# A change to a kernel

A Trainium2 kernel in raw Bass. Each change is traced through the code before it is run; then its result is given, and at the end why.

## The inputs

From the reference program:

~~~python
kernel_name = 'mk_gnn_resnorm_d4_gnn_r32_586bf6'
~~~

The reference program's inputs, by name, type and shape:

~~~text
x: float32 [3125, 128]
src: int32 [53125]
dst: int32 [53125]
edge_attr_128: float32 [53125, 128]
L0_gnn_eps1: float32 []
L0_gnn_w1a: float32 [128, 128]
L0_gnn_b1a: float32 [128]
L0_gnn_g1: float32 [128]
L0_gnn_bt1: float32 [128]
L0_gnn_w1b: float32 [128, 128]
L0_gnn_b1b: float32 [128]
L0_gnn_eps2: float32 []
L0_gnn_w2a: float32 [128, 128]
L0_gnn_b2a: float32 [128]
L0_gnn_g2: float32 [128]
L0_gnn_bt2: float32 [128]
L0_gnn_w2b: float32 [128, 128]
L0_gnn_b2b: float32 [128]
L1_gnn_msg_W1: float32 [384, 128]
L1_gnn_msg_b1: float32 [128]
L1_gnn_msg_W2: float32 [128, 128]
L1_gnn_msg_b2: float32 [128]
L1_gnn_upd_W1: float32 [256, 128]
L1_gnn_upd_b1: float32 [128]
L1_gnn_upd_W2: float32 [128, 128]
L1_gnn_upd_b2: float32 [128]
L1_gnn_ln_gamma: float32 [128]
L1_gnn_ln_beta: float32 [128]
L2_gnn_W1: float32 [3, 256, 256]
L2_gnn_b1: float32 [3, 256]
L2_gnn_gamma: float32 [3, 256]
L2_gnn_beta: float32 [3, 256]
L2_gnn_W2: float32 [3, 128, 256]
L2_gnn_b2: float32 [3, 128]
L3_gnn_W1: float32 [128, 128]
L3_gnn_b1: float32 [128]
L3_gnn_W2: float32 [128, 128]
L3_gnn_b2: float32 [128]
~~~

## The kernel

This version passes the check below. Parts that the changes do not touch are left out, as marked.

~~~python
from contextlib import ExitStack
import concourse.bass as bass
from concourse import mybir
F32 = mybir.dt.float32
I32 = mybir.dt.int32
ALU = mybir.AluOpType
ACT = mybir.ActivationFunctionType
AX = mybir.AxisListType
D = 128
N_NODES = 3125
N_TILES = -(-N_NODES // D)
NP = N_TILES * D
N_EDGES = 53125
GC = 4
GE = GC * D
NG = -(-N_EDGES // GE)
# ... lines 17 to 23 stand in the diff
WEIGHTS, _at = {}, 0
for _n, _w in ([("w1a", 1), ("w1b", 1), ("w2a", 1), ("w2b", 1), ("msg_xs", 1), ("msg_xd", 1), ("msg_e", 1),
                ("msg_2", 1), ("upd_x", 1), ("upd_a", 1), ("upd_2", 1), ("sage1", 1), ("sage2", 1)]
               + [(f"{k}{l}", w) for l in range(N_LAYERS2) for k, w in
                  (("eh", 2), ("ee", 2), ("eo_lo", 1), ("eo_hi", 1))]):
    WEIGHTS[_n] = (_at, _w * D)
    _at += _w * D
W_COLS = _at
COLS = ["b1a", "g1", "bt1", "b1b", "b2a", "g2", "bt2", "b2b", "upd_b1", "upd_b2", "sage_b1", "sage_b2"] + [
    f"{k}{l}{h}" for l in range(N_LAYERS2) for k in ("b", "g", "bt") for h in (0, 1)]
ROWS = ["msg_b1", "msg_b2", "ln_g", "ln_b"] + [f"eo_b{l}" for l in range(N_LAYERS2)]
class Count:
    def __init__(self, sem, by=1):
        self.sem, self.by, self.n = sem, by, 0
    def mark(self, ins):
        ins.then_inc(self.sem, self.by)
        self.n += self.by
        return (self.sem, self.n)
    def now(self):
        return (self.sem, self.n)
def wait(eng, *marks):
    for sem, value in marks:
        eng.wait_ge(sem, value)
def hold(eng, *marks):
    for mark in marks:
        wait(eng, mark)
        eng.nop(nofuse=True)
def build(nc, x_n, x_t, e_t, src_g, dst_g, dst_p, weights, cols, rows, eps, out, stop_at=None):
    pe, dve, act, pool, sp = nc.tensor, nc.vector, nc.scalar, nc.gpsimd, nc.sync
    with ExitStack() as ctx:
        def sb(name, shape, dt=F32):
            return ctx.enter_context(nc.sbuf_tensor(name, shape, dt))
        def sem(name):
            return ctx.enter_context(nc.semaphore(name))
        def dram(name, shape):
            return nc.dram_tensor(name, shape, F32, kind="Internal").ap()
        w_all = sb("w_all", [D, W_COLS])
        col_all = sb("col_all", [D, len(COLS)])
        row_all = sb("row_all", [D, len(ROWS) * D])
        eps_sb = sb("eps_sb", [D, 2])
        ident = sb("ident", [D, D])
        ones = sb("ones", [D, D])
        eps_c = sb("eps_c", [D, 1])
        node_no = sb("node_no", [D, NP])
        node_no_i = sb("node_no_i", [D, WIN], I32)
        dst_i = sb("dst_i", [D, NG * GC], I32)
        dst_rel = sb("dst_rel", [D, NG * GC])
        w0_i = sb("w0_i", [1, NG], I32)
        any_wide = sb("any_wide", [1, 1], I32)
        small = sb("small", [D, 64])
        diag = sb("diag", [D, D])
        xT = sb("xT", [D, NP])
        xN = sb("xN", [D, N_TILES, D])
        acc = sb("acc", [D, 2, NP])
        deg = sb("deg", [1, NP])
# ... lines 79 to 90 stand in the diff
        chan = sb("chan", [D, 32])
        banks = ctx.enter_context(nc.psum_tensor("banks", [D, 4, 512], F32))
        acc_ps = ctx.enter_context(nc.psum_tensor("acc_ps", [D, 2, 512], F32))
        st_ps = ctx.enter_context(nc.psum_tensor("st_ps", [D, 512], F32))
        x_ps = ctx.enter_context(nc.psum_tensor("x_ps", [D, 512], F32))
        tab0 = dram("tab0", [NP, D])
        tabs = dram("tabs", [NP, D])
        tabd = dram("tabd", [NP, D])
        tab2 = dram("tab2", [NP, 2 * D])
        pre_dram = dram("pre_dram", [NG, D, GC * 2 * D])
        v_done, a_done, p_done, g_done = (Count(sem(s)) for s in ("v_done", "a_done", "p_done", "g_done"))
        loaded = Count(sem("loaded"), 16)
# ... lines 103 to 118 stand in the diff
        oh_x, mm_x, add_x = (Count(sem(s)) for s in ("oh_x", "mm_x", "add_x"))
        def W(name, a=0, b=None):
            at, width = WEIGHTS[name]
            return w_all[:, at + a:at + (width if b is None else b)]
        def col(name):
            i = COLS.index(name)
            return col_all[:, i:i + 1]
# ... lines 126 to 140 stand in the diff
        g_done.mark(pool.memset(eps_c[:, :], EPS))
        z = g_done.mark(pool.memset(ident[:, :], 0.0))
        wait(pool, z)
        consts = g_done.mark(pool.affine_select(out=ident[:, :], in_=ident[:, :], compare_op=ALU.not_equal, fill=1.0,
                                                base=0, pattern=[[-1, D]], channel_multiplier=1))
        wait(dve, consts)
        t = v_done.mark(dve.tensor_copy(node_no[:, 0:WIN], node_no_i[:, :]))
        for k in range(1, N_WIN):
            wait(dve, t)
# ... lines 150 to 156 stand in the diff
        t = v_done.mark(dve.tensor_scalar(big, dst_rel[:, :], 0.0, 2.0 * NP, ALU.is_lt, ALU.mult))
        wait(dve, t)
        t = v_done.mark(dve.tensor_tensor(big, big, dst_rel[:, :], ALU.add))
        wait(dve, t)
        gmm = tA[:, 512:512 + 2 * NG]
        v_done.mark(dve.tensor_reduce(gmm[:, 0:NG], big.rearrange("p (g k) -> p g k", k=GC), AX.X, ALU.min))
        t = v_done.mark(dve.tensor_reduce(gmm[:, NG:2 * NG], dst_rel[:, :].rearrange("p (g k) -> p g k", k=GC),
                                          AX.X, ALU.max))
        wait(pe, t, consts)
        for h in range(2):
            t = p_done.mark(pe.transpose(x_ps[0:NG, h * D:(h + 1) * D], gmm[:, h * NG:(h + 1) * NG], ident[:, :]))
        wait(dve, t)
        v_done.mark(dve.tensor_reduce(small[0:NG, 1:2], x_ps[0:NG, 0:D], AX.X, ALU.min))
        t = v_done.mark(dve.tensor_reduce(small[0:NG, 2:3], x_ps[0:NG, D:2 * D], AX.X, ALU.max))
        wait(dve, t)
        t = v_done.mark(dve.tensor_tensor(small[0:NG, 3:4], small[0:NG, 2:3], small[0:NG, 1:2], ALU.subtract))
        wait(dve, t)
        t = v_done.mark(dve.tensor_scalar(small[0:NG, 4:5], small[0:NG, 3:4], float(WIDE_FROM), None, ALU.is_ge))
        wait(pe, t)
        t = p_done.mark(pe.matmul(x_ps[:, 256:257], ones[0:NG, :], small[0:NG, 4:5], start=True, stop=True))
        wait(dve, t)
        v_done.mark(dve.tensor_copy(any_wide[:, :], x_ps[0:1, 256:257]))
        t = v_done.mark(dve.tensor_scalar(small[0:NG, 5:6], x_ps[0:NG, 256:257], 0.0, None, ALU.is_equal))
        wait(dve, t)
        t = v_done.mark(dve.tensor_tensor(small[0:NG, 6:7], small[0:NG, 5:6], small[0:NG, 1:2], ALU.mult))
        wait(dve, t)
        t = v_done.mark(dve.tensor_scalar(diag[0:NG, 0:NG], ident[0:NG, 0:NG], small[0:NG, 6:7], None, ALU.mult))
        wait(pe, t)
        t = p_done.mark(pe.matmul(x_ps[:, 0:NG], ones[0:NG, :], diag[0:NG, 0:NG], start=True, stop=True))
        wait(dve, t)
        v_done.mark(dve.tensor_copy(w0_i[:, :], x_ps[0:1, 0:NG]))
        d3 = dst_rel[:, :].rearrange("p (g k) -> p g k", k=GC)
        windows = v_done.mark(dve.tensor_tensor(d3, d3, x_ps[:, 0:NG].unsqueeze(2).to_broadcast([D, NG, GC]),
                                                ALU.subtract))
        wait(dve, windows)
# ... lines 192 to 219 stand in the diff
                    wait(pe, (oh_x.sem, oh_x.n + at))
                    for h, (lhs, m) in enumerate(channels):
                        for c in range(GC):
# ... lines 223 to 236 stand in the diff
                    dve.tensor_tensor(oh_wide[:, :, :],
                                      node_no[:, bass.ds(k * WIN, WIN)].unsqueeze(1).to_broadcast([D, GC, WIN]),
                                      dst_rel[:, bass.ds(g * GC, GC)].unsqueeze(2).to_broadcast([D, GC, WIN]),
                                      ALU.is_equal).then_inc(oh_x.sem, 1)
                    wait(dve, (mm_x.sem, mm_x.n + at))
                    for h, (array, m) in enumerate(sums):
                        a = array[0:m, bass.ds(k * WIN, WIN)]
# ... lines 244 to 261 stand in the diff
            wait(dve, *clear_acc(1))
            wait(pool, *ready)
# ... lines 264 to 283 stand in the diff
        turn = [0]
        def bank():
            b = turn[0] % 4
            turn[0] += 1
            return b
        def blocks():
            return [(a, min(a + 512, NP)) for a in range(0, NP, 512)]
        def product_T(terms, ready, evacuate):
            wait(pe, *ready)
            marks = []
            for a, b in blocks():
                k = bank()
                if bank_free[k]:
                    wait(pe, bank_free[k])
                for n, (lhs, rhs) in enumerate(terms):
                    mm = pe.matmul(banks[:, k, 0:b - a], lhs, rhs[:, a:b], start=(n == 0), stop=(n == len(terms) - 1))
                done = p_done.mark(mm)
                marks.append((done, k, a, b))
                bank_free[k] = evacuate(banks[:, k, 0:b - a], a, b, done)
                last = bank_free[k]
            return last
        def to_act(out_, func, bias, scale=1.0):
            def evacuate(ps, a, b, done):
                wait(act, done)
                return a_done.mark(act.activation(out_[:, a:b], ps, func, bias=bias, scale=scale))
            return evacuate
        def turn_tiles(src_tile, out_block, ready):
            wait(pe, *ready)
            marks = []
            for t0 in range(0, N_TILES, 4):
                n = min(4, N_TILES - t0)
                k = bank()
                if bank_free[k]:
                    wait(pe, bank_free[k])
                for q in range(n):
                    done = p_done.mark(pe.transpose(banks[:, k, q * D:(q + 1) * D], src_tile(t0 + q), ident[:, :]))
                eng, cnt = (dve, v_done) if (t0 // 4) % 2 else (act, a_done)
                wait(eng, done)
                o, s = out_block(t0, n), banks[:, k, 0:n * D]
                bank_free[k] = cnt.mark(eng.tensor_copy(o, s) if eng is dve else eng.copy(o, s))
                marks.append(bank_free[k])
# ... lines 325 to 332 left out
        def write_table(src3, table, ready):
            wait(sp, *ready)
            return table_w.mark(sp.dma_start(table.rearrange("(t p) f -> p t f", p=D), src3))
        def node_product(src, rhs, width, ready, bias=None):
            wait(pe, *ready)
            per = 512 // width
            marks = []
            for t0 in range(0, N_TILES, per):
                n = min(per, N_TILES - t0)
                k = bank()
                if bank_free[k]:
                    wait(pe, bank_free[k])
                for q in range(n):
                    mm = pe.matmul(banks[:, k, q * width:(q + 1) * width], src[:, (t0 + q) * D:(t0 + q + 1) * D], rhs,
                                   start=True, stop=True)
                done = p_done.mark(mm)
                eng, cnt = (dve, v_done) if (t0 // per) % 2 else (act, a_done)
                wait(eng, done)
# ... lines 351 to 353 left out
                marks.append(bank_free[k])
            return marks[-2:]
        def norm_N(v3, ready, tmp3):
            mean, var, std, inv = (vec[:, k * N_TILES:(k + 1) * N_TILES] for k in range(4))
            wait(dve, *ready)
            t = v_done.mark(dve.tensor_reduce(mean, v3, AX.X, ALU.add))
            wait(dve, t)
            t = v_done.mark(dve.tensor_scalar(mean, mean, 1.0 / D, None, ALU.mult))
# ... lines 362 to 364 left out
            t = a_done.mark(act.activation(tmp3, v3, ACT.Square))
            wait(dve, t)
            t = v_done.mark(dve.tensor_reduce(var, tmp3, AX.X, ALU.add))
# ... lines 368 to 372 left out
            return v_done.mark(dve.tensor_tensor(v3, v3, inv.unsqueeze(2).to_broadcast([D, N_TILES, D]), ALU.mult))
        def add_and_norm(yT, ready):
            y3 = tN[:, :, 0:D]
            marks = T_to_N_wide(yT, ready)
            wait(dve, *marks)
            t = v_done.mark(dve.tensor_tensor(xN[:, :, :], xN[:, :, :], y3, ALU.add))
            return norm_N(xN[:, :, :], [t], y3)
        def T_to_N_wide(src, ready):
            wait(pe, *ready)
            marks = []
            for t0 in range(0, N_TILES, 4):
                n = min(4, N_TILES - t0)
                k = bank()
                if bank_free[k]:
                    wait(pe, bank_free[k])
                for q in range(n):
                    done = p_done.mark(pe.transpose(banks[:, k, q * D:(q + 1) * D],
                                                    src[:, (t0 + q) * D:(t0 + q + 1) * D], ident[:, :]))
                eng, cnt = (dve, v_done) if (t0 // 4) % 2 else (act, a_done)
                wait(eng, done)
                o, s = tN[:, t0:t0 + n, 0:D], banks[:, k, 0:n * D].rearrange("p (t f) -> p t f", f=D)
                bank_free[k] = cnt.mark(eng.tensor_copy(o, s) if eng is dve else eng.copy(o, s))
# ... lines 395 to 401 stand in the diff
            hid = acc[:, 1, :]
            c = chan
            wait(dve, summed, one)
            t = v_done.mark(dve.scalar_tensor_tensor(out=a0, in0=inT[:, :], scalar=one_eps[:, layer:layer + 1], in1=a0,
                                                     op0=ALU.mult, op1=ALU.add))
            t = product_T([(W(wa), a0)], [t], to_act(hid, ACT.Identity, col(ba)))
            wait(dve, t)
            t = v_done.mark(dve.tensor_reduce(c[:, 0:1], hid[:, 0:N_NODES], AX.X, ALU.add))
            wait(dve, t)
            t = v_done.mark(dve.tensor_scalar(c[:, 1:2], c[:, 0:1], -1.0 / N_NODES, None, ALU.mult))
            wait(act, t)
            t = a_done.mark(act.activation(a0[:, 0:N_NODES], hid[:, 0:N_NODES], ACT.Square, bias=c[:, 1:2],
                                           accum_out=c[:, 2:3]))
            wait(act, t)
            t = a_done.mark(act.activation(c[:, 3:4], c[:, 2:3], ACT.Sqrt, bias=eps_c[:, :], scale=1.0 / N_NODES))
            wait(dve, t)
            t = v_done.mark(dve.reciprocal(c[:, 4:5], c[:, 3:4]))
            wait(dve, t)
            t = v_done.mark(dve.tensor_tensor(c[:, 5:6], c[:, 4:5], col(g_), ALU.mult))
            wait(dve, t)
            t = v_done.mark(dve.scalar_tensor_tensor(out=c[:, 6:7], in0=c[:, 1:2], scalar=c[:, 5:6], in1=col(bt),
                                                     op0=ALU.mult, op1=ALU.add))
# ... lines 424 to 430 stand in the diff
        s = sum_neighbours(tab0, [t1])
        t = gin(1, tA, "w2a", "b2a", "g2", "bt2", "w2b", "b2b", ACT.Identity, s)
        xn_ready = add_and_norm(tA, [t])
        xt_ready = N_to_T(xN, xT, [xn_ready])
        def block1(xn_ready, xt_ready):
            m = node_product(xT, W("msg_xs"), D, xt_ready)
            t = write_table(tN[:, :, 0:D], tabs, m)
            wait(act, t)
            wait(dve, t)
            m = node_product(xT, W("msg_xd"), D, [])
            wait(dve, *m)
            bias = row("msg_b1").unsqueeze(1).to_broadcast([D, N_TILES, D])
            t = v_done.mark(dve.tensor_tensor(tN[:, :, 0:D], tN[:, :, 0:D], bias, ALU.add))
            t = write_table(tN[:, :, 0:D], tabd, [t])
            wait(dve, *clear_acc(1))
            wait(pool, t)
# ... lines 447 to 486 stand in the diff
            for k in range(4):
                bank_free[k] = pre.now()
            a0, a1 = acc[:, 0, :], acc[:, 1, :]
            t = product_T([(W("msg_2"), a0), (row("msg_b2")[0:1, :], deg)], [sc_add.now()], to_act(a1, ACT.Identity, 0.0))
            t = product_T([(W("upd_x"), xT), (W("upd_a"), a1)], [t, *xt_ready], to_act(a0, ACT.Silu, col("upd_b1")))
            t = product_T([(W("upd_2"), a0)], [t], to_act(tA, ACT.Identity, col("upd_b2")))
# ... lines 493 to 495 left out
            t = v_done.mark(dve.tensor_tensor(y3, y3, xN[:, :, :], ALU.add))
            t = norm_N(y3, [t], tN[:, :, D:2 * D])
            wait(dve, t)
            t = v_done.mark(dve.tensor_tensor(y3, y3, row("ln_g").unsqueeze(1).to_broadcast([D, N_TILES, D]), ALU.mult))
            wait(dve, t)
            t = v_done.mark(dve.tensor_tensor(y3, y3, row("ln_b").unsqueeze(1).to_broadcast([D, N_TILES, D]), ALU.add))
            wait(dve, t)
            t = v_done.mark(dve.tensor_tensor(xN[:, :, :], xN[:, :, :], y3, ALU.add))
            xn = norm_N(xN[:, :, :], [t], y3)
            return xn, N_to_T(xN, xT, [xn])
        def block2(xn_ready, xt_ready):
            hT, h_ready = xT, list(xt_ready)
            for l in range(N_LAYERS2):
                c = chan
                SG, AB, B1, MEAN, EX2, VAR, S, SH, LOW = (c[:, 2 * k:2 * k + 2] for k in range(9))
                gam, bet, b1 = (col_all[:, COLS.index(f"{k}{l}0"):COLS.index(f"{k}{l}0") + 2] for k in ("g", "bt", "b"))
                t = v_done.mark(dve.tensor_scalar(SG, gam, 0.0, 2.0, ALU.is_ge, ALU.mult))
                wait(dve, t)
                t = v_done.mark(dve.tensor_scalar(SG, SG, -1.0, None, ALU.add))
                wait(dve, t)
                v_done.mark(dve.tensor_tensor(B1, SG, b1, ALU.mult))
                t = v_done.mark(dve.tensor_tensor(AB, SG, gam, ALU.mult))
                wait(dve, t)
                t = v_done.mark(dve.tensor_scalar(AB, AB, TINY, None, ALU.max))
                def spread(cols2, dst, t):
                    for h in range(2):
                        wait(dve, t)
                        t = v_done.mark(dve.tensor_scalar(diag[:, :], ident[:, :], cols2[:, h:h + 1], None, ALU.mult))
                        wait(pe, t)
                        t = p_done.mark(pe.matmul(x_ps[:, 0:D], ones[:, :], diag[:, :], start=True, stop=True))
                        wait(dve, t)
                        t = v_done.mark(dve.tensor_copy(dst[:, h * D:(h + 1) * D], x_ps[:, 0:D]))
                    return t
                t = spread(SG, sgn, t)
                wait(dve, t)
                v_done.mark(dve.tensor_tensor(W(f"eh{l}"), W(f"eh{l}"), sgn[:, :], ALU.mult))
                t = v_done.mark(dve.tensor_tensor(W(f"ee{l}"), W(f"ee{l}"), sgn[:, :], ALU.mult))
                m = node_product(hT, W(f"eh{l}"), 2 * D, [t] + h_ready)
# ... lines 534 to 600 stand in the diff
                t = v_done.mark(dve.tensor_tensor(VAR, EX2, VAR, ALU.subtract))
                wait(dve, t)
                t = v_done.mark(dve.tensor_scalar(VAR, VAR, 0.0, None, ALU.max))
                wait(act, t)
                t = a_done.mark(act.activation(S, VAR, ACT.Sqrt, bias=eps_c[:, :]))
                wait(dve, t)
                t = v_done.mark(dve.reciprocal(S, S))
                t = v_done.mark(dve.tensor_tensor(MEAN, MEAN, B1, ALU.add))
                wait(dve, t)
                t = v_done.mark(dve.tensor_tensor(SH, B1, MEAN, ALU.subtract))
                wait(dve, t)
                t = v_done.mark(dve.tensor_tensor(S, S, AB, ALU.mult))
# ... lines 613 to 615 left out
                t = v_done.mark(dve.tensor_tensor(LOW, LOW, bet, ALU.mult))
                wait(dve, t)
                t = v_done.mark(dve.tensor_tensor(LOW, LOW, SH, ALU.add))
                wait(dve, t)
                t = v_done.mark(dve.tensor_scalar(LOW, LOW, -1.0, None, ALU.mult))
                v_done.mark(dve.tensor_tensor(SH, SH, S, ALU.mult))
                wait(dve, v_done.now())
# ... lines 623 to 652 stand in the diff
                wait(dve, t)
                v_done.mark(dve.tensor_tensor(v_row[:, :], x_ps[0:1, 0:D], row(f"eo_b{l}")[0:1, :], ALU.add))
                v_done.mark(dve.tensor_scalar(W(f"eo_lo{l}"), W(f"eo_lo{l}"), S[:, 0:1], None, ALU.mult))
                t = v_done.mark(dve.tensor_scalar(W(f"eo_hi{l}"), W(f"eo_hi{l}"), S[:, 1:2], None, ALU.mult))
                func = ACT.Relu if l < N_LAYERS2 - 1 else ACT.Identity
                t = product_T([(W(f"eo_lo{l}"), acc[:, 0, :]), (W(f"eo_hi{l}"), acc[:, 1, :]), (v_row[:, :], deg)],
                              [t, sc_add.now()], to_act(tA, func, 0.0))
# ... lines 660 to 663 left out
        def block3(xn_ready):
            t = write_table(xN[:, :, :], tab0, [xn_ready])
            for layer, (w, b) in enumerate((("sage1", "sage_b1"), ("sage2", "sage_b2"))):
                s = sum_neighbours(tab0, [t])
                t = product_T([(W(w), acc[:, 0, :])], [s], to_act(tA, ACT.Relu, col(b)))
# ... lines 669 to 679 left out
        wait(sp, xn_ready)
        full = N_NODES // D
        out_w.mark(sp.dma_start(out[0:full * D, :].rearrange("(t p) f -> p t f", p=D), xN[:, 0:full, :]))
        out_w.mark(sp.dma_start(out[full * D:N_NODES, :], xN[0:N_NODES - full * D, full, :]))
        wait(sp, out_w.now(), table_w.now(), *[q.now() for q in pre_out])
WIDE_FROM = WIN
def kernel(**inputs):
# ... lines 687 to 695 left out
    src = padded(a["src"], (EP,), NP - 1).reshape(NG, GC, D)
    dst = padded(a["dst"], (EP,), -1).reshape(NG, GC, D)
# ... lines 698 to 729 left out
~~~

## The check

Each version is built for the chip and then run in the instruction-level simulator with its race detector on. The run must end, and the outputs must be finite and agree with the reference within bounds. A version can fail by a data race, a semaphore race, a deadlock, NaN or inf, wrong values, a read of memory that it has not written, or a refusal by the build. The simulator fills memory that was never written with NaN and refuses most reads of bytes that still belong to an earlier tile. The race detector takes semaphore waits and drains, with what follows from them, as order. Queue order serves between TensorE's matmuls and transposes, except in the row-tile case below; on another engine it does not order a compute instruction's write after an earlier compute instruction's read, whatever the distance. It also counts as data races, when nothing orders them, two engines on one PSUM bank and 32-partition quadrant, reads included; two matmuls from different row tiles of one tiling mode into one bank and quadrant; and two Pool instructions in which different Q7 cores both read or both write the same 16 partitions, the cores being counted from each operand's start partition. A wait on an engine's compute instruction covers its earlier compute instructions. Most reads of SBUF or PSUM bytes last written under another tensor's name are refused, padding included.

## Change 1, to the kernel above

~~~diff
--- before.py
+++ after.py
@@ -17,7 +17,10 @@
 EP = NG * GE
 WIN = 64
 N_WIN = NP // WIN
-UNROLL = 4
+SLOTS = 4
+UNROLL = 8
+W0_AHEAD = 4
+LAPS = UNROLL // SLOTS
 EPS = 1e-5
 TINY = 1e-30
 N_LAYERS2 = 3
@@ -79,12 +82,14 @@
         tA = sb("tA", [D, NP])
         tN = sb("tN", [D, N_TILES, 2 * D])
         vec = sb("vec", [D, 4 * N_TILES])
-        m_ring = sb("m_ring", [D, UNROLL, GC, 2 * D])
-        e_ring = sb("e_ring", [D, UNROLL, GE])
+        m_ring = sb("m_ring", [D, SLOTS, GC, 2 * D])
+        e_ring = sb("e_ring", [D, SLOTS, GE])
         idx_ring = sb("idx_ring", [D, UNROLL, 2, GC], I32)
         oh_ring = sb("oh_ring", [D, 2, GC, WIN])
         oh_wide = sb("oh_wide", [D, GC, WIN])
-        sq_ring = sb("sq_ring", [D, 2, GC, 2 * D])
+        sq_ring = sb("sq_ring", [D, 2, GC * 2 * D])
+        win_ring = sb("win_ring", [WIN, 2, 2 * D])
+        sums_row = sb("sums_row", [1, 512])
         sgn = sb("sgn", [D, 2 * D])
         low = sb("low", [D, 2 * D])
         v_row = sb("v_row", [1, D])
@@ -103,16 +108,19 @@
         table_w = Count(sem("table_w"), 16)
         out_w = Count(sem("out_w"), 16)
         idx_in = [Count(sem(f"idx_in{j}"), 16) for j in range(UNROLL)]
-        e_in = [Count(sem(f"e_in{j}"), 16) for j in range(UNROLL)]
-        rows_in = [Count(sem(f"rows_in{j}"), 16) for j in range(UNROLL)]
-        pre_in = [Count(sem(f"pre_in{j}"), 16) for j in range(UNROLL)]
-        pre_out = [Count(sem(f"pre_out{j}"), 16) for j in range(UNROLL)]
+        e_in = [Count(sem(f"e_in{j}"), 16) for j in range(SLOTS)]
+        rows_in = [Count(sem(f"rows_in{j}"), 16) for j in range(SLOTS)]
+        pre_in = [Count(sem(f"pre_in{j}"), 16) for j in range(SLOTS)]
+        pre_out = [Count(sem(f"pre_out{j}"), 16) for j in range(SLOTS)]
         e_relu = Count(sem("e_relu"))
         ve_mm = Count(sem("ve_mm"))
         pre = Count(sem("pre"))
         msg = Count(sem("msg"))
         sq = Count(sem("sq"))
         st_mm = Count(sem("st_mm"))
+        sq_add = Count(sem("sq_add"))
+        win_out = Count(sem("win_out"))
+        win_t = Count(sem("win_t"))
         oh = Count(sem("oh"))
         sc_mm = Count(sem("sc_mm"))
         sc_add = Count(sem("sc_add"))
@@ -126,15 +134,17 @@
         def row(name):
             i = ROWS.index(name)
             return row_all[:, i * D:(i + 1) * D]
-        for q, (c, k) in enumerate(((sc_mm, UNROLL), (st_mm, UNROLL), (ve_mm, UNROLL), (pre, 2), (sc_add, 2))):
+        for q, (c, k) in enumerate(((sc_mm, UNROLL), (st_mm, UNROLL), (sq, SLOTS), (ve_mm, SLOTS), (pre, 2), (sc_add, 2),
+                                 (sq_add, 2), (win_out, 2), (win_t, 2))):
             pool.memset(small[:, 16 + q:17 + q], 0.0).then_inc(c.sem, k)
             c.n = k
         g_done.mark(pool.memset(small[:, 0:1], 0.0))
-        for dst, src in ((w_all[:, :], weights), (col_all[:, :], cols), (dst_i[:, :], dst_p), (xT[:, :], x_t),
+        for n, (dst, src) in enumerate(((w_all[:, :], weights), (col_all[:, :], cols), (dst_i[:, :], dst_p), (xT[:, :], x_t),
                          (row_all[:, :], rows.partition_broadcast(D).rearrange("p a f -> p (a f)")),
                          (eps_sb[:, :], eps.partition_broadcast(D).rearrange("p a f -> p (a f)")),
-                         (xN[:, :, :], x_n.rearrange("(t p) f -> p t f", p=D))):
-            in_ = loaded.mark(sp.dma_start(dst, src))
+                         (xN[:, :, :], x_n.rearrange("(t p) f -> p t f", p=D)))):
+            (pre_out[n - 3].mark(act.dma_start(dst, src)) if n >= 3 else loaded.mark(sp.dma_start(dst, src)))
+        in_ = (loaded.now(), *[q.now() for q in pre_out])
         wait(pool, g_done.now())
         g_done.mark(pool.iota(node_no_i[:, :], [[1, WIN]], base=0, channel_multiplier=0))
         g_done.mark(pool.memset(ones[:, :], 1.0))
@@ -150,7 +160,7 @@
             last = v_done.mark(dve.tensor_scalar(node_no[:, k * WIN:(k + 1) * WIN], node_no[:, 0:WIN],
                                                  float(k * WIN), None, ALU.add))
         deg0 = v_done.mark(dve.memset(deg[:, :], 0.0))
-        wait(dve, in_)
+        wait(dve, *in_)
         t = v_done.mark(dve.tensor_copy(dst_rel[:, :], dst_i[:, :]))
         wait(dve, t)
         big = tA[:, 0:NG * GC]
@@ -192,28 +202,37 @@
         wait(pe, windows)
         wide_v = dve.value_load(any_wide[0:1, 0:1], min_val=0, max_val=NG)
         wide_p = pe.value_load(any_wide[0:1, 0:1], min_val=0, max_val=NG)
-        def load_idx(g, i, j, srcs, free):
-            hold(sp, *free)
+        def lap(i, j):
+            return i * LAPS + j // SLOTS + 1
+        def load_idx(g, j, srcs, done):
+            hold(sp, (done.sem, done.n + g - (UNROLL - 1)))
             for k, a in enumerate(srcs):
                 sp.dma_start(idx_ring[:, j, k, :], a[bass.ds(g, 1), :, :].rearrange("a p k -> (a p) k")
                              ).then_inc(idx_in[j].sem, 16)
-        def gather(i, j, tables):
-            hold(pool, (idx_in[j].sem, idx_in[j].n + 16 * len(tables) * (i + 1)))
+        def gather(i, j, tables, free):
+            hold(pool, (idx_in[j].sem, idx_in[j].n + 16 * len(tables) * (i + 1)), *free)
             for k, (table, at, width) in enumerate(tables):
                 for c in range(GC):
-                    pool.indirect_dma_start(m_ring[:, j, c, at:at + width], None, table[:, :],
+                    pool.indirect_dma_start(m_ring[:, j % SLOTS, c, at:at + width], None, table[:, :],
                                             bass.IndirectOffsetOnAxis(ap=idx_ring[:, j, k, c:c + 1], axis=0)
-                                            ).then_inc(rows_in[j].sem, 16)
-        def load_e(g, i, j):
-            hold(sp, (ve_mm.sem, ve_mm.n + g - (UNROLL - 1)))
-            sp.dma_start(e_ring[:, j, :], e_t[:, bass.ds(g * GE, GE)]).then_inc(e_in[j].sem, 16)
+                                            ).then_inc(rows_in[j % SLOTS].sem, 16)
+        def rows_ready(i, j, tables=1):
+            q = rows_in[j % SLOTS]
+            return (q.sem, q.n + 16 * GC * tables * lap(i, j))
+        def e_ready(i, j):
+            return (e_in[j % SLOTS].sem, e_in[j % SLOTS].n + 16 * lap(i, j))
+        def load_e(g, j):
+            hold(sp, (ve_mm.sem, ve_mm.n + g - (SLOTS - 1)))
+            sp.dma_start(e_ring[:, j % SLOTS, :], e_t[:, bass.ds(g * GE, GE)]).then_inc(e_in[j % SLOTS].sem, 16)
+        def window_starts(i, j0, w0):
+            w0 |= {j: dve.value_load(w0_i[0:1, bass.ds(i * UNROLL + j, 1)], min_val=0, max_val=N_NODES - 1)
+                   for j in range(j0, j0 + W0_AHEAD)}
         def one_hot(g, j):
             wait(dve, (sc_mm.sem, sc_mm.n + g - 1))
             dve.tensor_tensor(oh_ring[:, j % 2, :, :], node_no[:, 0:WIN].unsqueeze(1).to_broadcast([D, GC, WIN]),
                               dst_rel[:, bass.ds(g * GC, GC)].unsqueeze(2).to_broadcast([D, GC, WIN]),
                               ALU.is_equal).then_inc(oh.sem, 1)
-        def segment_mm(g, j, ready, channels):
-            wait(pe, *ready)
+        def wide_mm(g, channels):
             with pe.If(wide_p > 0):
                 with pe.Fori(1, N_WIN) as k:
                     at = g * (N_WIN - 1) + k
@@ -223,14 +242,7 @@
                             mm = pe.matmul(x_ps[0:m, h * WIN:(h + 1) * WIN], lhs(c), oh_wide[:, c, :],
                                            start=(c == 0), stop=(c == GC - 1))
                     mm.then_inc(mm_x.sem, 1)
-            wait(pe, (oh.sem, oh.n + g + 1))
-            wait(pe, (sc_add.sem, sc_add.n + g - 1))
-            for h, (lhs, m) in enumerate(channels):
-                for c in range(GC):
-                    mm = pe.matmul(acc_ps[0:m, j % 2, h * WIN:(h + 1) * WIN], lhs(c), oh_ring[:, j % 2, c, :],
-                                   start=(c == 0), stop=(c == GC - 1))
-            mm.then_inc(sc_mm.sem, 1)
-        def segment_add(g, j, sums):
+        def wide_add(g, sums):
             with dve.If(wide_v > 0):
                 with dve.Fori(1, N_WIN) as k:
                     at = g * (N_WIN - 1) + k
@@ -244,18 +256,34 @@
                         add = dve.tensor_tensor(a, a, x_ps[0:m, h * WIN:(h + 1) * WIN], ALU.add)
                     add.then_inc(add_x.sem, 1)
                     wait(dve, (add_x.sem, add_x.n + at))
-            wait(dve, (sc_mm.sem, sc_mm.n + g + 1))
+        def segment_mm(g, j, ready, channels):
+            wait(pe, *ready)
+            wide_mm(g, channels)
+            wait(pe, (oh.sem, oh.n + g + 1))
+            wait(pe, (sc_add.sem, sc_add.n + g - 1))
+            for h, (lhs, m) in enumerate(channels):
+                for c in range(GC):
+                    mm = pe.matmul(acc_ps[0:m, j % 2, h * WIN:(h + 1) * WIN], lhs(c), oh_ring[:, j % 2, c, :],
+                                   start=(c == 0), stop=(c == GC - 1))
+            mm.then_inc(sc_mm.sem, 1)
+        def segment_add(g, w0, product, ps, sums):
+            wait(dve, (product.sem, product.n + g + 1))
             wait(dve, (sc_add.sem, sc_add.n + g))
-            w0 = dve.value_load(w0_i[0:1, bass.ds(g, 1)], min_val=0, max_val=N_NODES - 1)
             for h, (array, m) in enumerate(sums):
                 a = array[0:m, bass.ds(w0, WIN)]
-                add = dve.tensor_tensor(a, a, acc_ps[0:m, j % 2, h * WIN:(h + 1) * WIN], ALU.add)
+                add = dve.tensor_tensor(a, a, ps[0:m, h * WIN:(h + 1) * WIN], ALU.add)
             add.then_inc(sc_add.sem, 1)
         def segments_counted():
             for c in (oh, sc_mm, sc_add):
                 c.n += NG
             for c in (oh_x, mm_x, add_x):
                 c.n += NG * (N_WIN - 1)
+        def rings_counted(idx=0, e=0, rows=0, pre_o=0, pre_i=0):
+            for q in idx_in:
+                q.n += 16 * idx * NG // UNROLL
+            for qs, k in ((e_in, e), (rows_in, GC * rows), (pre_out, pre_o), (pre_in, pre_i)):
+                for q in qs:
+                    q.n += 16 * k * NG // SLOTS
         def clear_acc(halves):
             return [v_done.mark(dve.memset(acc[:, h, :], 0.0)) for h in range(halves)]
         def sum_neighbours(table, ready, with_degree=False):
@@ -264,20 +292,23 @@
             wait(sp, sc_mm.now(), st_mm.now())
             sums = [(acc[:, 0, :], D)] + ([(deg, 1)] if with_degree else [])
             with nc.Fori(0, NG // UNROLL) as i:
+                w0 = {}
                 for j in range(UNROLL):
                     g = i * UNROLL + j
-                    load_idx(g, i, j, [src_g], [(sc_mm.sem, sc_mm.n + g - (UNROLL - 1))])
-                    gather(i, j, [(table, 0, D)])
+                    r = j % SLOTS
+                    if j % W0_AHEAD == 0:
+                        window_starts(i, j, w0)
+                    load_idx(g, j, [src_g], sc_mm)
+                    gather(i, j, [(table, 0, D)], [(sc_mm.sem, sc_mm.n + g - (SLOTS - 1))])
+                    wide_add(g, sums)
                     one_hot(g, j)
                     if j:
-                        segment_add(g - 1, j - 1, sums)
-                    chans = [(lambda c, j=j: m_ring[:, j, c, 0:D], D)] + (
+                        segment_add(g - 1, w0[j - 1], sc_mm, acc_ps[:, (j - 1) % 2, :], sums)
+                    chans = [(lambda c, r=r: m_ring[:, r, c, 0:D], D)] + (
                         [(lambda c: ones[:, 0:1], 1)] if with_degree else [])
-                    segment_mm(g, j, [(rows_in[j].sem, rows_in[j].n + 16 * GC * (i + 1))], chans)
-                segment_add(i * UNROLL + UNROLL - 1, UNROLL - 1, sums)
-            for j in range(UNROLL):
-                idx_in[j].n += 16 * NG // UNROLL
-                rows_in[j].n += 16 * GC * NG // UNROLL
+                    segment_mm(g, j, [rows_ready(i, j)], chans)
+                segment_add(g, w0[j], sc_mm, acc_ps[:, j % 2, :], sums)
+            rings_counted(idx=1, rows=1)
             segments_counted()
             return sc_add.now()
         bank_free = [None] * 4
@@ -395,7 +426,7 @@
                 marks.append(bank_free[k])
             return marks[-2:]
         one_eps = eps_sb
-        wait(dve, in_)
+        wait(dve, *in_)
         one = v_done.mark(dve.tensor_scalar(one_eps[:, :], eps_sb[:, :], 1.0, None, ALU.add))
         def gin(layer, inT, wa, ba, g_, bt, wb, bb, func, summed):
             a0 = acc[:, 0, :]
@@ -424,7 +455,7 @@
             wait(act, t)
             t = a_done.mark(act.activation(a0, hid, ACT.Relu, bias=c[:, 6:7], scale=c[:, 5:6]))
             return product_T([(W(wb), a0)], [t], to_act(tA, func, col(bb)))
-        s = sum_neighbours(x_n, [in_], with_degree=True)
+        s = sum_neighbours(x_n, list(in_), with_degree=True)
         t = gin(0, xT, "w1a", "b1a", "g1", "bt1", "w1b", "b1b", ACT.Relu, s)
         m = T_to_N_wide(tA, [t])
         t1 = write_table(tN[:, :, 0:D], tab0, m)
@@ -447,40 +478,42 @@
             wait(sp, sc_mm.now(), st_mm.now())
             def edge_product(i, j):
                 g = i * UNROLL + j
-                wait(pe, (e_in[j].sem, e_in[j].n + 16 * (i + 1)))
+                wait(pe, e_ready(i, j))
                 wait(pe, (pre.sem, pre.n + g - 1))
                 for c in range(GC):
-                    mm = pe.matmul(banks[:, 2 * (j % 2), c * D:(c + 1) * D], e_ring[:, j, c * D:(c + 1) * D],
+                    mm = pe.matmul(banks[:, 2 * (j % 2), c * D:(c + 1) * D], e_ring[:, j % SLOTS, c * D:(c + 1) * D],
                                    W("msg_e"), start=True, stop=True)
                 mm.then_inc(ve_mm.sem, 1)
             sums = [(acc[:, 0, :], D)]
             with nc.Fori(0, NG // UNROLL) as i:
+                w0 = {}
                 edge_product(i, 0)
                 for j in range(UNROLL):
                     g = i * UNROLL + j
-                    load_idx(g, i, j, [src_g, dst_g], [(sc_mm.sem, sc_mm.n + g - (UNROLL - 1))])
-                    load_e(g, i, j)
-                    gather(i, j, [(tabs, 0, D), (tabd, D, D)])
-                    wait(dve, (rows_in[j].sem, rows_in[j].n + 32 * GC * (i + 1)))
+                    r = j % SLOTS
+                    if j % W0_AHEAD == 0:
+                        window_starts(i, j, w0)
+                    load_idx(g, j, [src_g, dst_g], sc_mm)
+                    load_e(g, j)
+                    gather(i, j, [(tabs, 0, D), (tabd, D, D)], [(sc_mm.sem, sc_mm.n + g - (SLOTS - 1))])
+                    wait(dve, rows_ready(i, j, tables=2))
                     wait(dve, (ve_mm.sem, ve_mm.n + g + 1))
-                    a, b = m_ring[:, j, :, 0:D], m_ring[:, j, :, D:2 * D]
+                    a, b = m_ring[:, r, :, 0:D], m_ring[:, r, :, D:2 * D]
                     dve.tensor_tensor(a, a, banks[:, 2 * (j % 2), :].rearrange("p (c f) -> p c f", f=D),
                                       ALU.add).then_inc(msg.sem, 1)
-                    one_hot(g, j)
                     wait(dve, (msg.sem, msg.n + g + 1))
                     dve.tensor_tensor(a, a, b, ALU.add).then_inc(pre.sem, 1)
+                    wide_add(g, sums)
+                    one_hot(g, j)
                     if j:
-                        segment_add(g - 1, j - 1, sums)
+                        segment_add(g - 1, w0[j - 1], sc_mm, acc_ps[:, (j - 1) % 2, :], sums)
                     wait(act, (pre.sem, pre.n + g + 1))
                     act.activation(a, a, ACT.Silu).then_inc(sq.sem, 1)
                     if j + 1 < UNROLL:
                         edge_product(i, j + 1)
-                    segment_mm(g, j, [(sq.sem, sq.n + g + 1)], [(lambda c, j=j: m_ring[:, j, c, 0:D], D)])
-                segment_add(i * UNROLL + UNROLL - 1, UNROLL - 1, sums)
-            for j in range(UNROLL):
-                idx_in[j].n += 32 * NG // UNROLL
-                e_in[j].n += 16 * NG // UNROLL
-                rows_in[j].n += 32 * GC * NG // UNROLL
+                    segment_mm(g, j, [(sq.sem, sq.n + g + 1)], [(lambda c, r=r: m_ring[:, r, c, 0:D], D)])
+                segment_add(g, w0[j], sc_mm, acc_ps[:, j % 2, :], sums)
+            rings_counted(idx=2, e=1, rows=2)
             for c in (ve_mm, pre, msg, sq):
                 c.n += NG
             segments_counted()
@@ -534,67 +567,81 @@
                 t = write_table(tN[:, :, :], tab2, m)
                 wait(pool, t)
                 wait(sp, sc_mm.now(), st_mm.now())
-                t = v_done.mark(dve.memset(small[:, 8:12], 0.0))
+                zero = small[:, 8:9]
+                sq_acc = acc[:, 0, 0:GC * 2 * D]
+                v_done.mark(dve.memset(sq_acc, 0.0))
+                t = v_done.mark(dve.memset(zero, 0.0))
                 wait(pe, t)
-                pe.matmul(st_ps[:, 0:4], ones[:, :], small[:, 8:12], start=True, stop=False, skip_group_check=True)
+                wait(dve, t)
+                pe.matmul(st_ps[0:1, :], zero, node_no[:, 0:512], start=True, stop=False, skip_group_check=True)
                 def relu_e(i, j):
                     if l:
-                        g = i * UNROLL + j
-                        hold(act, (e_in[j].sem, e_in[j].n + 16 * (i + 1)))
-                        act.activation(e_ring[:, j, :], e_ring[:, j, :], ACT.Relu).then_inc(e_relu.sem, 1)
+                        hold(act, e_ready(i, j))
+                        e = e_ring[:, j % SLOTS, :]
+                        act.activation(e, e, ACT.Relu).then_inc(e_relu.sem, 1)
                 def edge_product(i, j):
                     g = i * UNROLL + j
-                    if l:
-                        wait(pe, (e_relu.sem, e_relu.n + g + 1))
-                    else:
-                        wait(pe, (e_in[j].sem, e_in[j].n + 16 * (i + 1)))
+                    wait(pe, (e_relu.sem, e_relu.n + g + 1) if l else e_ready(i, j))
                     wait(pe, (pre.sem, pre.n + g - 1))
                     for c_ in range(GC):
                         mm = pe.matmul(banks[:, 2 * (j % 2) + c_ // 2, (c_ % 2) * 256:(c_ % 2) * 256 + 256],
-                                       e_ring[:, j, c_ * D:(c_ + 1) * D], W(f"ee{l}"), start=True, stop=True)
+                                       e_ring[:, j % SLOTS, c_ * D:(c_ + 1) * D], W(f"ee{l}"), start=True, stop=True)
                     mm.then_inc(ve_mm.sem, 1)
+                def add_squares(g, j):
+                    wait(dve, (sq.sem, sq.n + g + 1))
+                    wait(dve, (sq_add.sem, sq_add.n + g))
+                    dve.tensor_tensor(sq_acc, sq_acc, sq_ring[:, j % 2, :], ALU.add).then_inc(sq_add.sem, 1)
                 with nc.Fori(0, NG // UNROLL) as i:
                     relu_e(i, 0)
                     edge_product(i, 0)
                     for j in range(UNROLL):
                         g = i * UNROLL + j
-                        load_idx(g, i, j, [src_g], [(st_mm.sem, st_mm.n + g - (UNROLL - 1)),
-                                                    (pre_out[j].sem, pre_out[j].n + 16 * i)])
-                        load_e(g, i, j)
-                        gather(i, j, [(tab2, 0, 2 * D)])
-                        wait(dve, (rows_in[j].sem, rows_in[j].n + 16 * GC * (i + 1)))
+                        r = j % SLOTS
+                        load_idx(g, j, [src_g], st_mm)
+                        load_e(g, j)
+                        gather(i, j, [(tab2, 0, 2 * D)],
+                               [(st_mm.sem, st_mm.n + g - (SLOTS - 1)), (sq.sem, sq.n + g - (SLOTS - 1)),
+                                (pre_out[r].sem, pre_out[r].n + 16 * (lap(i, j) - 1))])
+                        wait(dve, rows_ready(i, j))
                         wait(dve, (ve_mm.sem, ve_mm.n + g + 1))
-                        p = m_ring[:, j, :, :].rearrange("p c f -> p (c f)")
+                        p = m_ring[:, r, :, :].rearrange("p c f -> p (c f)")
                         v = banks[:, 2 * (j % 2):2 * (j % 2) + 2, :].rearrange("p b f -> p (b f)")
                         dve.tensor_tensor(p, p, v, ALU.add).then_inc(pre.sem, 1)
+                        if j:
+                            add_squares(g - 1, j - 1)
                         if j + 1 < UNROLL:
                             relu_e(i, j + 1)
                             edge_product(i, j + 1)
                         hold(act, (pre.sem, pre.n + g + 1))
                         act.dma_start(pre_dram[bass.ds(g, 1), :, :].rearrange("a p k -> (a p) k"), p
-                                      ).then_inc(pre_out[j].sem, 16)
-                        wait(act, (st_mm.sem, st_mm.n + g - 1))
-                        act.activation(sq_ring[:, j % 2, :, :].rearrange("p c f -> p (c f)"), p, ACT.Square
-                                       ).then_inc(sq.sem, 1)
-                        wait(pe, (sq.sem, sq.n + g + 1))
-                        for c_ in range(GC):
-                            for k, a in enumerate((m_ring[:, j, c_, 0:D], m_ring[:, j, c_, D:2 * D],
-                                                   sq_ring[:, j % 2, c_, 0:D], sq_ring[:, j % 2, c_, D:2 * D])):
-                                mm = pe.matmul(st_ps[:, k:k + 1], a, ones[:, 0:1], start=False, stop=False,
-                                               skip_group_check=True)
+                                      ).then_inc(pre_out[r].sem, 16)
+                        wait(act, (sq_add.sem, sq_add.n + g - 1))
+                        act.activation(sq_ring[:, j % 2, :], p, ACT.Square).then_inc(sq.sem, 1)
+                        wait(pe, (pre.sem, pre.n + g + 1))
+                        for h in range(2):
+                            mm = pe.matmul(st_ps[0:1, :], ones[:, 0:1], p[:, h * 512:(h + 1) * 512],
+                                           start=False, stop=False, skip_group_check=True)
                         mm.then_inc(st_mm.sem, 1)
-                for j in range(UNROLL):
-                    idx_in[j].n += 16 * NG // UNROLL
-                    e_in[j].n += 16 * NG // UNROLL
-                    rows_in[j].n += 16 * GC * NG // UNROLL
-                    pre_out[j].n += 16 * NG // UNROLL
-                for q in (ve_mm, pre, sq, st_mm) + ((e_relu,) if l else ()):
+                    add_squares(g, j)
+                rings_counted(idx=1, e=1, rows=1, pre_o=1)
+                for q in (ve_mm, pre, sq, st_mm, sq_add) + ((e_relu,) if l else ()):
                     q.n += NG
                 for k in range(4):
                     bank_free[k] = pre.now()
                 wait(dve, st_mm.now())
-                v_done.mark(dve.tensor_scalar(MEAN, st_ps[:, 0:2], 1.0 / N_EDGES, None, ALU.mult))
-                t = v_done.mark(dve.tensor_scalar(EX2, st_ps[:, 2:4], 1.0 / N_EDGES, None, ALU.mult))
+                t = v_done.mark(dve.tensor_copy(sums_row[:, :], st_ps[0:1, :]))
+                wait(pe, t, sq_add.now())
+                for h in range(2):
+                    for k in range(2):
+                        pe.matmul(x_ps[:, h:h + 1], sums_row[0:1, k * 256 + h * D:k * 256 + (h + 1) * D],
+                                  ones[0:1, 0:1], start=(k == 0), stop=(k == 1))
+                    for k in range(GC):
+                        mm = pe.matmul(x_ps[:, 2 + h:3 + h], sq_acc[:, k * 256 + h * D:k * 256 + (h + 1) * D],
+                                       ones[:, 0:1], start=(k == 0), stop=(k == GC - 1))
+                t = p_done.mark(mm)
+                wait(dve, t)
+                v_done.mark(dve.tensor_scalar(MEAN, x_ps[:, 0:2], 1.0 / N_EDGES, None, ALU.mult))
+                t = v_done.mark(dve.tensor_scalar(EX2, x_ps[:, 2:4], 1.0 / N_EDGES, None, ALU.mult))
                 wait(dve, t)
                 t = v_done.mark(dve.tensor_tensor(VAR, MEAN, MEAN, ALU.mult))
                 wait(dve, t)
@@ -623,30 +670,57 @@
                 v_done.mark(dve.tensor_tensor(SH, SH, bet, ALU.add))
                 t = spread(LOW, low, v_done.now())
                 wait(dve, t, *clear_acc(2))
-                wait(sp, *[q.now() for q in pre_out], st_mm.now(), sc_mm.now())
+                wait(sp, *[q.now() for q in pre_out], st_mm.now(), sq.now(), sc_mm.now())
                 sums = [(acc[:, 0, :], D), (acc[:, 1, :], D)]
+                def transpose_window(g, j):
+                    wait(pe, (win_out.sem, win_out.n + g + 1))
+                    hold(pe, (sc_add.sem, sc_add.n + g - 1))
+                    for h in range(2):
+                        mm = pe.transpose(banks[:, j % 2, h * WIN:(h + 1) * WIN],
+                                          win_ring[:, j % 2, h * D:(h + 1) * D], ident[0:WIN, 0:WIN])
+                    mm.then_inc(win_t.sem, 1)
                 with nc.Fori(0, NG // UNROLL) as i:
+                    w0 = {}
                     for j in range(UNROLL):
                         g = i * UNROLL + j
-                        p = m_ring[:, j, :, :]
-                        hold(sp, (sc_mm.sem, sc_mm.n + g - (UNROLL - 1)))
+                        r = j % SLOTS
+                        p = m_ring[:, r, :, :]
+                        if j % W0_AHEAD == 0:
+                            window_starts(i, j, w0)
+                        hold(sp, (sc_mm.sem, sc_mm.n + g - (SLOTS - 1)))
                         sp.dma_start(p.rearrange("p c f -> p (c f)"),
                                      pre_dram[bass.ds(g, 1), :, :].rearrange("a p k -> (a p) k")
-                                     ).then_inc(pre_in[j].sem, 16)
-                        one_hot(g, j)
-                        wait(dve, (pre_in[j].sem, pre_in[j].n + 16 * (i + 1)))
+                                     ).then_inc(pre_in[r].sem, 16)
+                        wait(dve, (pre_in[r].sem, pre_in[r].n + 16 * lap(i, j)))
                         dve.tensor_tensor(p, p, low[:, :].unsqueeze(1).to_broadcast([D, GC, 2 * D]), ALU.max
                                           ).then_inc(msg.sem, 1)
+                        wide_add(g, sums)
+                        one_hot(g, j)
+                        if j >= 2:
+                            segment_add(g - 2, w0[j - 2], win_t, banks[:, j % 2, :], sums)
+                        wait(pe, (msg.sem, msg.n + g + 1))
+                        wide_mm(g, [(lambda c_, r=r: m_ring[:, r, c_, 0:D], D),
+                                    (lambda c_, r=r: m_ring[:, r, c_, D:2 * D], D)])
+                        wait(pe, (oh.sem, oh.n + g + 1))
+                        wait(pe, (win_out.sem, win_out.n + g - 1))
+                        for c_ in range(GC):
+                            mm = pe.matmul(acc_ps[0:WIN, j % 2, 0:2 * D], oh_ring[:, j % 2, c_, :], m_ring[:, r, c_, :],
+                                           start=(c_ == 0), stop=(c_ == GC - 1))
+                        mm.then_inc(sc_mm.sem, 1)
                         if j:
-                            segment_add(g - 1, j - 1, sums)
-                        segment_mm(g, j, [(msg.sem, msg.n + g + 1)],
-                                   [(lambda c_, j=j: m_ring[:, j, c_, 0:D], D),
-                                    (lambda c_, j=j: m_ring[:, j, c_, D:2 * D], D)])
-                    segment_add(i * UNROLL + UNROLL - 1, UNROLL - 1, sums)
-                for j in range(UNROLL):
-                    pre_in[j].n += 16 * NG // UNROLL
-                msg.n += NG
+                            transpose_window(g - 1, j - 1)
+                        wait(act, (sc_mm.sem, sc_mm.n + g + 1))
+                        wait(act, (win_t.sem, win_t.n + g - 1))
+                        act.copy(win_ring[:, j % 2, :], acc_ps[0:WIN, j % 2, 0:2 * D]).then_inc(win_out.sem, 1)
+                    transpose_window(g, j)
+                    for k in (1, 0):
+                        segment_add(g - k, w0[j - k], win_t, banks[:, (j - k) % 2, :], sums)
+                rings_counted(pre_i=1)
+                for q in (msg, win_out, win_t):
+                    q.n += NG
                 segments_counted()
+                for k in range(4):
+                    bank_free[k] = sc_add.now()
                 wait(pe, v_done.now(), sc_add.now())
                 pe.matmul(x_ps[0:1, 0:D], SH[:, 0:1], W(f"eo_lo{l}"), start=True, stop=False)
                 t = p_done.mark(pe.matmul(x_ps[0:1, 0:D], SH[:, 1:2], W(f"eo_hi{l}"), start=False, stop=True))
~~~

### Trace

1. Hunks in order.
   - Constants: UNROLL becomes 8, with SLOTS 4, W0_AHEAD 4 and LAPS 2.
   - Buffers: idx_ring gets eight slots, m_ring and e_ring keep four, sq_ring is flattened, and win_ring and sums_row are new.
   - Semaphores: the e_in/rows_in/pre rings have four each, idx_in has eight; sq_add, win_out and win_t are new.
   - Seeds: sc_mm 8, st_mm 8, sq 4, ve_mm 4, the others 2.
   - Loads: n = 3..6 move to ACT on pre_out.
   - Helpers: lap, load_idx, gather, rows_ready, window_starts, wide_mm, wide_add, segment_add, rings_counted.
   - sum_neighbours, block1, both block2 loops, and the statistics through st_ps row 0, sq_acc and x_ps.

2. Space and counts. NP = 3200 and NG = 104. Partition bytes: the constants through dst_rel and small total about 38 KB. xT, xN, acc, deg, tA and tN add 102,400. vec, m_ring, e_ring, idx_ring, oh_ring, oh_wide and sq_ring add about 36.5 KB. win_ring and sums_row add 4,096, the rest about 2.7 KB. Near 184,000 bytes is far below 208 KiB. 104/8 = 13 trips; no remainder is lost.

3. Seeds and counters. Lowest wait values at first use: load_idx 8+0-7 = 1; gather on sc_mm 8-3 = 5; load_e 4-3 = 1; win_out 2-1 = 1. None is negative. rings_counted adds 16*104//8 = 208 per idx_in, which is 13 loads, and 16*GC*26 per rows_in, which is 26 laps. lap(0,0) = 1, lap(0,4) = 2, lap(12,7) = 26: they agree.

4. Initial loads. Do all readers wait on all four ACT DMAs? `in_ = (loaded.now(), *[q.now() for q in pre_out])` is taken after the marks, and DVE and the first gather wait on every entry. pre_out.n is then 16, so the first statistics lap waits for 16, not 0. `list(in_)` suits the `*ready` unpack. Unseen lines cannot be checked for another use of in_.

5. Ring reuse in sum_neighbours. Group 8 reloads idx slot 0 after sc_mm base+1, so group 0's matmul is done, hence its gather too. Group 4's gather writes m_ring slot 0 after `sc_mm.n + g - (SLOTS - 1)` = base+1, again group 0. At a phase start, g = 0 waits base-3, which is old group 100, the last user of slot 0. rows_in's second lap can begin only after PE waited on the first, so no wait is met by a foreign increment.

6. Window registers. `w0 |= {...}` mutates the caller's dictionary. At j = 4 the add for group 3 uses w0[3] loaded at j = 0; after the loop w0[7] is used. Index 3124+64 = 3188 stays within 3200. The number of live registers is not decided by the printed lines.

7. wide_add before one_hot. Could wide_add(g) update acc while segment_add(g-2) is unfinished? Its oh_x increment is a later DVE instruction; PE waits on oh_x, and DVE waits on mm_x, which carries completion back. Afterwards `wait(dve, (add_x.sem, add_x.n + at))` precedes segment_add(g-1). For deadlock, PE reaches wide_mm(g) after sc_mm(g-1), which needs oh(g-1) and sc_add(g-3), both earlier in DVE order. The cycle does not exist.

8. block1. edge_product(g+1) needs pre(g-1) and e_in(g+1); load_e(g+1) needs ve_mm(g-3). Silu(g) follows pre(g), and segment_mm(g) follows sq(g). gather(g+4) waits sc_mm(g), which carries the ACT and DVE uses of that slot.

9. Statistics start. sq_acc lies over acc half 0. Is an old PE read of acc still open? DVE evacuates part of node_product after waiting on its p_done, later on PE than the old product_T, so the memset is ordered. `pe.matmul(st_ps[0:1, :], zero, node_no[:, 0:512], start=True` is 128 by 1 against 128 by 512: one bank, finite data, zero result, bits set over 512 columns of quadrant 0. The Trainium skill's PSUM page says later matmuls without first_mm add where the bit is set, as needed here.

10. Statistics loop, groups 0, 1, 2, 103. Square(0) fills sq_ring 0 and add_squares(0) follows pre(1) on DVE. Square(2) waits sq_add base+1, group 0 added. add_squares waits `sq_add.n + g`, ordering the in-place sum. The loop tail adds groups 7, 15 ... 103. gather(4) waits st_mm, sq and pre_out for group 0: the PE reader, the ACT reader and the DMA reader. SP no longer waits on pre_out, but it writes only idx_ring there. ACT's relu_e(g+1) waits for load_e(g+1), which waits ve_mm(g-3); no loop of waits.

11. Folding. Columns of st_ps hold c and c+2 for c = 0, 1, so k*256+h*D over two k gives the channel sums. sq_acc keeps four c, and four matmuls sum them. K = 1 and K = 128 operands match their ones slices. Each start clears bits, but the earlier column's group is finished, and data stays. PE waits the copy and `sq_add.now()` after its count was raised; DVE waits t before MEAN. clear_acc(2) comes after that wait.

12. Second loop operands. oh_ring as lhsT is [128, 64], m_ring moving is [128, 256], output acc_ps [64, 256]. ACT copies to win_ring [64, 256]. Each transpose takes [64, 128] with ident [64, 64] into [128, 64], matching `ps[0:m, h * WIN:(h + 1) * WIN]`. The order of lhs and rhs is consistent with the sums wanted.

13. Its synchronisation. mm(2) waits win_out base+1, so ACT finished reading acc_ps bank 0. copy(2) waits win_t base+1, so win_ring 0 was transposed. transpose(2) waits sc_add base+1, so DVE finished bank 0 of banks. DVE reading bank (g-1)%2 while PE writes bank g%2 is no conflict. mm(8) follows transpose(7) at the tail; DVE's tail does groups 6 then 7, keeping sc_add in sequence. transpose(7) needs sc_add(5), done at j = 7. The first transpose follows msg(0), hence phase one's DVE bank reads. SP waits sq.now() as well before overwriting m_ring.

14. Leaving the loop. win_out, win_t and msg rise by 104, segments_counted raises sc_add, and bank_free is set from that value, so product_T waits for the last read of banks. The next acc_ps writers wait sc_add, which implies win_out.

15. Weighing. No fault was met on the printed lines. The riskiest new access is PE's transpose into banks 0 and 1 against DVE's add, closed by `hold(pe, (sc_add.sem, sc_add.n + g - 1))`; next is m_ring under the ACT square, closed by the sq wait in gather. What remains open is register pressure and unseen lines. The forecast is a pass.

Verdict before the run: it passes the check (chance of passing: 80 in 100).

### Result

The version passed the check.

## Why change 1 passed

A near version failed with a data race:

~~~text
RaceCondition: Single-core race (core 0)
WRITE(m_ring) without proper synchronization with prior op READ(m_ring) which is Activation instruction #410, but this WRITE is only synchronized with Activation instructions through #408. The current op is SDMA packets on HWDGE queue of SP (qSPDynamicHW) engines 0,1,2,3,4,5,6,7,8,9,10,11,12,13,14,15 (#737 on engine 0).
Prior Instruction I-5103 : ACT Activation wait:S[sq_add]>=R[Activation_tmp_5100] out=[dt.float32@sq_ring_set:[[2048, 128], [1, 1024]]] in=[dt.float32@m_ring_set+2048:[[4096, 128], [1, 1024]], 0, 1, 0] func=ActivationFunctionType.Square  update:S[sq]++1
[cut]
~~~

From that version to this one:

~~~diff
--- before.py
+++ after.py
@@ -671,5 +671,5 @@
                 t = spread(LOW, low, v_done.now())
                 wait(dve, t, *clear_acc(2))
-                wait(sp, *[q.now() for q in pre_out], st_mm.now(), sc_mm.now())
+                wait(sp, *[q.now() for q in pre_out], st_mm.now(), sq.now(), sc_mm.now())
                 sums = [(acc[:, 0, :], D), (acc[:, 1, :], D)]
                 def transpose_window(g, j):
~~~

The place most easily broken is the start of block2's second loop, where SP reloads m_ring from pre_dram while the last ACT squares may still be reading it. In the kernel before the change PE ran `wait(pe, (sq.sem, sq.n + g + 1))` before the statistics matmuls, so SP's wait on `st_mm.now()` implied that every Square had finished. Now those matmuls read m_ring directly after `wait(pe, (pre.sem, pre.n + g + 1))`, so st_mm covers the Squares only through group 101, whose `add_squares` precedes pre(103) on DVE; the Squares of groups 102 and 103 are left open. The pre_out waits cover the ACT-issued DMAs but not these last Squares, and the loop's own `hold(sp, (sc_mm.sem, sc_mm.n + g - (SLOTS - 1)))` concerns PE's older reads.

`sq.now()` in SP's wait restores the order; sq.n has by then been raised by NG = 104, so it covers group 103. The near version lacked just that term. Its message pairs an SP-queue WRITE of m_ring with a Square reading `m_ring_set+2048`. At 1024 elements per slot that is slot 2, likely group 102, its last user.

The deciding rule comes from the check and the message: a write needs a semaphore path from the earlier read on another engine. In the first loop, gather's `(sq.sem, sq.n + g - (SLOTS - 1))` does the same job. Whether the near race corrupts data on a chip: not run.

The trace in hindsight. The forecast was right. Step 13 decided it: "SP waits sq.now() as well before overwriting m_ring", though it did not say that st_mm had ceased to imply the last Squares. Step 15 ranked the transpose first and, for m_ring under the square, named only the wait in gather, not this reload. Step 10 is false in "it writes only idx_ring there": SP also writes e_ring through `load_e(g, j)`. The conclusion survives, since pre_out guards m_ring only and e_ring is held by ve_mm. Of the other counts, 208 per idx_in and 183,864 bytes recompute. Steps 4 and 6 left open unseen uses of in_ and register pressure; the pass settles both for build and simulator.

To carry over. When a change makes a matmul drop its read of another engine's result, and with it the wait on that engine, recheck every later overwrite that relied on the matmul's semaphore to cover that engine's read, including the one at the next loop's start.
